# A change to a kernel

A Trainium2 kernel in raw Bass. Each change is traced through the code before it is run; then its result is given, and at the end why.

## The inputs

From the reference program:

~~~python
kernel_name = 'mk_sandwich_d1_jaxref_r4_263028'
_drawn_inputs = setup_inputs
def setup_inputs(seed: int=0):
    np.random.seed(seed)
    _w = jnp.asarray
    def _L0_attn_setup():
        import jax, jax.numpy as jnp
        import numpy as np
        B, S, DM = (2, 512, 512)
        H, KVH, HD = (16, 4, 128)
        REP = H // KVH
        ROPE_BASE = 10000.0
        EPS = 1e-06
        def _rope_tables(seq_len, dim):
            inv_freq = 1.0 / ROPE_BASE ** (jnp.arange(0, dim, 2, dtype=jnp.float32) / dim)
            t = jnp.arange(seq_len, dtype=jnp.float32)
            freqs = jnp.outer(t, inv_freq)
            emb = jnp.concatenate([freqs, freqs], -1)
            return (jnp.cos(emb), jnp.sin(emb))
        def _rotate_half(x):
            d = x.shape[-1] // 2
            return jnp.concatenate([-x[..., d:], x[..., :d]], axis=-1)
        key = jax.random.key(seed)
        k0, k1, k2, k3, k4 = jax.random.split(key, 5)
        w = lambda k, o, i: jax.random.normal(k, (o, i), jnp.float32) * (1.0 / np.sqrt(i))
        return {'x': jax.random.normal(k0, (B, S, DM), jnp.float32), 'Wq': w(k1, H * HD, DM), 'Wk': w(k2, KVH * HD, DM), 'Wv': w(k3, KVH * HD, DM), 'Wo': w(k4, DM, H * HD)}
    _L0_attn_in = _L0_attn_setup()
    def _L0_ffn_setup():
        import jax, jax.numpy as jnp
        import numpy as np
        def _sparsify_2to4(h):
            B, S, I = h.shape
            g = h.reshape(B, S, I // 4, 4)
            a = jnp.abs(g)
            _, idx = jax.lax.top_k(a, 2)
            pos = jnp.arange(4)
            mask = (pos == idx[..., 0:1]) | (pos == idx[..., 1:2])
            return (g * mask.astype(g.dtype)).reshape(B, S, I)
        key = jax.random.key(seed)
        k1, k2, k3, k4 = jax.random.split(key, 4)
        B, S, H, I = (4, 512, 512, 2048)
        x = jax.random.normal(k1, (B, S, H), dtype=jnp.float32)
        w_gate = jax.random.normal(k2, (H, I), dtype=jnp.float32) / np.sqrt(H)
        w_up = jax.random.normal(k3, (H, I), dtype=jnp.float32) / np.sqrt(H)
        w_down = jax.random.normal(k4, (I, H), dtype=jnp.float32) / np.sqrt(I)
        return {'x': x, 'w_gate': w_gate, 'w_up': w_up, 'w_down': w_down}
    _L0_ffn_in = _L0_ffn_setup()
    _d = {'L0_attn_x': _L0_attn_in['x'], 'L0_attn_Wq': _L0_attn_in['Wq'], 'L0_attn_Wk': _L0_attn_in['Wk'], 'L0_attn_Wv': _L0_attn_in['Wv'], 'L0_attn_Wo': _L0_attn_in['Wo'], 'L0_ffn_w_gate': _L0_ffn_in['w_gate'], 'L0_ffn_w_up': _L0_ffn_in['w_up'], 'L0_ffn_w_down': _L0_ffn_in['w_down']}
    _x0 = _d['L0_attn_x']
    _d['L0_attn_x'] = jax.random.normal(jax.random.fold_in(jax.random.key(seed), 1), (2, 1024, 512), dtype=_x0.dtype)
    del _x0
    return _d
def setup_inputs(seed=0):
    import zlib
    import numpy as np
    out = dict(_drawn_inputs(seed))
    spreads = {}
    factors = {}
    for name, (base, spread) in spreads.items():
        noise = np.random.default_rng([zlib.crc32(name.encode()), seed]).standard_normal(out[name].shape)
        drawn = base * np.exp(spread * noise) if base else spread * noise
        out[name] = jnp.asarray(drawn.astype(out[name].dtype))
    for name, factor in factors.items():
        out[name] = (out[name] * factor).astype(out[name].dtype)
    return out
~~~

## The kernel

This version passes the check below. Parts that the changes do not touch are left out, as marked.

~~~python
import math
from contextlib import ExitStack
import numpy as np
import concourse.bass as bass
from concourse import mybir
ALU = mybir.AluOpType
ACT = mybir.ActivationFunctionType
F32 = mybir.dt.float32
F32R = mybir.dt.float32r
BF16 = mybir.dt.bfloat16
P = 128
B, S, DM = 2, 1024, 512
# ... lines 13 to 15 left out
TT = S // P
# ... lines 17 to 19 left out
SLOTS = UNITS * 8
# ... lines 21 to 46 left out
def add_beat(y):
    n = down_beat(y)
    return n if n >= SLOTS or n < EDGE else n + 1
# ... lines 50 to 53 left out
def same_place(y):
    return max([i for i in range(y) if down_place(i) == down_place(y)], default=-1)
# ... lines 56 to 76 left out
def v_slot(i):
    b, c = i // TT, i % TT
    return 31 + c if b else c - 1 if c > 1 else -1
def value_at(s):
    return next((i for i in range(B * TT) if s >= 0 and v_slot(i) == s), None)
# ... lines 82 to 85 left out
JOBS = [(kind, b, t) for kind, b in (("in", 0), ("in", 1), ("res", 0), ("mid", 0), ("res", 1), ("mid", 1),
                                     ("out", 0), ("out", 1)) for t in range(TT)]
TURNS = [j for j in JOBS if j[0] in ("in", "mid")]
ADDS = [j for j in JOBS if j[0] in ("res", "out")]
ROWS = [j for j in JOBS[TT:-TT] if j[:2] != ("mid", 1)]
# ... lines 91 to 95 left out
def sum_tick(kind, b, t):
    if kind == "res":
        return tick_a(32 * b + 26 + t)
    return tick_f(65 + t if b else add_beat(24 + t) + (t == TT - 1))
# ... lines 100 to 115 left out
FIRST = JOBS[:TT]
def add_tick(job):
    return sum_tick(*job) + (2 if job in ENDING else 1)
LATER = JOBS[TT:-TT]
ENDING = JOBS[-TT:]
# ... lines 121 to 166 left out
    def wait_ge(self, semaphore, count):
        if count > self.passed.get(id(semaphore), 0):
            self.passed[id(semaphore)] = count
            self.engine.wait_ge(semaphore, count)
def build(nc, x, wq, wk, wv, wo, wg, wu, wd, cos_t, sin_t, causal, eye, x1, v_rest, s_keep, w_keep, out):
    with ExitStack() as ctx:
# ... lines 173 to 179 left out
        def sem(name):
            return ctx.enter_context(nc.semaphore(name))
# ... lines 182 to 188 left out
        Y = sb("y_acc", [P, TT, DM])
# ... lines 190 to 211 left out
        last_rows = over("last_rows", [P, TT, W], F32, place["x_hi"])
# ... lines 213 to 232 left out
        def pair_of(j):
            if j == 1:
                return psOD, Y[:, 0:2, :], Y[:, 2:4, :], Q[:, 1, :, :]
            return psQ, M1, M2, Q[:, j % 4, :, :]
        def pair_landed(gate, j):
            if j >= BY_DVE:
                gate.wait_ge(ld_xq, 64 * (j - BY_DVE + 1))
        def query_lows(gate, j):
            gate.wait_ge(dve_fl, 1)
            gate.wait_ge(pool_fl, j)
# ... lines 243 to 254 left out
                                              for c in (0, 2)]
        raw_t1, raw_t3 = scr[:, 9:11, :], scr[:, 11:13, :]
        raw_t2, raw_t4 = [stage[:, i:i + 2, :] for i in ((0, 2) if (len(PLAN) - 1) % RING_W > 1 else (2, 0))]
        gates = [scr[:, i, :] for i in (9, 10, 11)]
        least, most = [scr[:, 0, :], scr[:, 2, :]], [scr[:, 1, :], scr[:, 3, :]]
        second, least_23, most_23 = [scr[:, i, :] for i in (4, 5, 12)]
        c01h = [c01, c23]
        c23s, pws, qws, rrs = [msk[:, i, :] for i in range(2, 6)]
        m2s, m0s = m2_rows[:, :], qws
        def hid1(u, i, h):
            if i > 1:
                return stage[:, 2 * (i - 2) + h, :]
            return hid[:, 2 * i + h, :] if u % 2 else hid_0[i][:, h, :]
        def sum_raw(r):
            half, a = sum_place(r)
            return part[:, half, 2 * a:2 * a + 2, :]
        def sum_split(r):
            half, a = sum_place(r)
            return Xh[:, half, 2 * a:2 * a + 2, :], Xl[:, half, 2 * a:2 * a + 2, :]
        def down_weight(u, i):
            if u % 2 and (i < 3 or second_half(u)):
                return (Dh[i], Dl[i]) if i < 3 else (Kh[:, :], Kl[:, :])
            return Oh[:, i, :], Ol[:, i, :]
        def down_raw(u, i):
            return raw_odd[i][:, :] if u % 2 else raw_even[:, i, :]
        def bank(name):
            return ctx.enter_context(nc.psum_tensor(name, [P, W], F32))
        psS, psY, psSt = [bank(name) for name in ("bank_s", "bank_y", "bank_st")]
        psOD = ctx.enter_context(nc.psum_tensor("bank_od", [P, 2, W], F32))
        psO, psD = psOD[:, 0, :], psOD[:, 1, :]
        psQ = ctx.enter_context(nc.psum_tensor("bank_q", [P, 2, W], F32))
        psT = bank("bank_t")
        psG = [psQ[:, 0, :], psS[:, :]]
        psU = [psQ[:, 1, :], psT[:, :]]
        psX = [psY, psSt]
        gX, uX, gY, uY = psQ[:, 0, :], psQ[:, 1, :], psT[:, :], psSt[:, :]
        def value_bank(i):
            if i < 2:
                return (psY[:, :], psO)[i]
# ... lines 294 to 299 stand in the diff
            gate.wait_ge(dve_hl, 4 * d + i + 1)
        def hidden(d):
            return big_h[:, d % 2, :, :], big_l[:, d % 2, :, :]
        sums = psOD[:, :, 0:2 * VP].rearrange("p g (i d) -> p g i d", i=2)
        def turn_bank(k):
            if k < TT:
                return [psS, psO, psD, psY, psS, psY, psSt, psT][k]
            return psT if k < 3 * TT else psX[k % 2]
        ident_ld = sem("ident_ld")
        mask_ld = sem("mask_ld")
        tab_ld = [sem("tab_ld0"), sem("tab_ld1")]
        const_ok = sem("const_ok")
        dve_const = sem("dve_const")
        ld_w = [sem(f"ld_w{i}") for i in range(RING_W)]
        ld_in = [sem(f"ld_in{t}") for t in range(TT)]
        ld_row = [sem(f"ld_row{i}") for i in range(RING_R)]
        st_row = [sem(f"st_row{i}") for i in range(RING_R)]
        ld_mid = [sem(f"ld_mid{i}") for i in range(4)]
        ld_end = [sem(f"ld_end{t}") for t in range(TT)]
        st_end = sem("st_end")
        ld_xq = sem("ld_xq")
        act_wh = sem("act_wh")
        pool_wl = sem("pool_wl")
        dve_bn = sem("dve_bn")
        dve_var = sem("dve_var")
        dve_agg = sem("dve_agg")
        pool_rs = sem("pool_rs")
        pool_sh = sem("pool_sh")
        act_nm = sem("act_nm")
        dve_out = sem("dve_out")
        dve_nm = sem("dve_nm")
        pe_xt = sem("pe_xt")
        act_xh = sem("act_xh")
        dve_xl = sem("dve_xl")
        pool_add = sem("pool_add")
        pe_q, pe_k, pe_v = sem("pe_q"), sem("pe_k"), sem("pe_v")
        pe_kt = sem("pe_kt")
        pe_s, pe_pv, pe_st, pe_y = sem("pe_s"), sem("pe_pv"), sem("pe_st"), sem("pe_y")
        act_ke, act_kh, act_ktr = sem("act_ke"), sem("act_kh"), sem("act_ktr")
        act_v = sem("act_v")
        st_v = [sem("st_v0"), sem("st_v1")]
        ld_v = [sem("ld_v0"), sem("ld_v1")]
        act_qe, act_qh = sem("act_qe"), sem("act_qh")
        pe_at = sem("pe_at")
        act_st, act_ah, act_a = sem("act_st"), sem("act_ah"), sem("act_a")
        dve_q, dve_x, dve_f = sem("dve_q"), sem("dve_x"), sem("dve_f")
        dve_k1, dve_k2, dve_kx, dve_kf = sem("dve_k1"), sem("dve_k2"), sem("dve_kx"), sem("dve_kf")
        dve_s = sem("dve_s")
        dve_den, dve_share, dve_al, dve_y = [sem(n) for n in ("dve_den", "dve_share", "dve_al", "dve_y")]
        dve_fl, dve_kl = sem("dve_fl"), sem("dve_kl")
        pool_fl, pool_kl = sem("pool_fl"), sem("pool_kl")
        pe_g, pe_u, pe_d = sem("pe_g"), sem("pe_u"), sem("pe_d")
        ld_s = [sem(f"ld_s{i}") for i in range(4)]
        st_s = [sem(f"st_s{i}") for i in range(4)]
        dve_s1, dve_ss, act_ss, dve_sl = [sem(n) for n in ("dve_s1", "dve_ss", "act_ss", "dve_sl")]
        dve_t, act_t, pool_t = sem("dve_t"), sem("act_t"), sem("pool_t")
        ld_r = [sem(f"ld_r{i}") for i in range(RING)]
        st_k = [sem(f"st_k{i}") for i in range(8)]
        ld_d = [sem(f"ld_d{i}") for i in range(8)]
        act_d, pool_d = sem("act_d"), sem("pool_d")
        pe_gx, pe_ux = sem("pe_gx"), sem("pe_ux")
        act_n, act_s, act_aa = sem("act_n"), sem("act_s"), sem("act_aa")
        dve_cg, dve_cu, dve_hx = sem("dve_cg"), sem("dve_cu"), sem("dve_hx")
# ... lines 363 to 369 stand in the diff
                return Y[:, job[2], :]
            if job in ENDING:
                return last_rows[:, job[2], :]
            if job[:2] == ("mid", 1):
                return scr[:, 9 + job[2] % 4, :]
            return xr[:, ROWS.index(job) % RING_R, :]
        def rows_wait(gate, job):
            if job[0] == "in" and job[1] == 0:
                gate.wait_ge(ld_in[job[2]], 16)
            elif job in ENDING:
                gate.wait_ge(ld_end[job[2]], 16)
            elif job[:2] == ("mid", 1):
                gate.wait_ge(ld_mid[job[2] % 4], 16 * (job[2] // 4 + 1))
            else:
                i = ROWS.index(job)
                gate.wait_ge(ld_row[i % RING_R], 16 * (i // RING_R + 1))
        def split_wait(gate, piece):
            k = PIECE[piece]
            gate.wait_ge(pool_wl, k + 1)
        def halves(kind, b, t):
            return 2 * b + t // 4
        def dest(piece):
            kind, u, i = piece
            if kind == "v":
                return Xh[:, 3 - 2 * u, i, :], Xl[:, 3 - 2 * u, i, :]
            if kind == "d":
                return down_weight(u, i)
            if kind == "o":
                return Oh[:, i, :], Ol[:, i, :]
            i = {"q": i, "k": 4, "g": i, "u": 4 + i}[kind]
            return Wh[i], Wl[i]
        def sums_kept(gate, half):
            for buffer in ((0, 1) if half == 3 else (2, 3)):
                gate.wait_ge(st_s[buffer], 32 * sum(sum_buffer(r) == buffer for r in range(ROUNDS)))
        def hid1_free(gate, u, i, h):
            if i < 2 and u == NU + 1:
                gate.wait_ge(dve_hl, EDGE)
            elif i < 2 and u > NU + 1:
                gate.wait_ge(dve_hl, 4 * (2 * (u - 2) + h) + i + 1)
            elif i < 2:
                gate.wait_ge(pe_u, EDGE)
                gate.wait_ge(st_k[5 if i else 7], 32 * NU)
            elif u == NU:
                gate.wait_ge(pool_t, 4)
            else:
                gate.wait_ge(dve_hl, 4 * (2 * (u - 1) + h) + i + 1)
        @block.sync
        def _(sp):
# ... lines 418 to 459 left out
            def load_sums(r):
# ... lines 461 to 463 left out
                g.wait_ge(pe_v, B * TT)
# ... lines 465 to 498 left out
            def load_down(u, i):
                g.wait_ge(pe_d, 8 * u if (u, i) == (NU, 3) else 8 * (u - 1))
# ... lines 501 to 504 left out
            def store_last(t):
                if t < TT - 4:
                    g.wait_ge(pool_add, ADDS.index(("out", 1, t)) + 1)
# ... lines 508 to 510 left out
            def store_rows(job):
                kind, b, t = job
                i = ROWS.index(job)
                g.wait_ge(pool_add, ADDS.index(job) + 1)
# ... lines 515 to 526 left out
            def store_values(i):
                g.wait_ge(act_v, i + 1)
                sp.dma_start(v_rest[i // TT, i % TT, :, :], fresh[i % 2][:, P:W]).then_inc(st_v[i % 2], 16)
            def load_values(p, part):
# ... lines 531 to 534 left out
                for i in (TT * b + c, TT * b + c + 1):
# ... lines 536 to 542 left out
            def rows_in(t):
                sp.dma_start(Y[:, t, :], x[0, t * P:(t + 1) * P, :]).then_inc(ld_in[t], 16)
# ... lines 545 to 552 left out
            for t in range(4, TT):
# ... lines 554 to 570 left out
            for kind, i in TICKS:
# ... lines 572 to 600 left out
                if kind == "f":
                    for t in range(TT):
# ... lines 603 to 611 left out
                for job in at(tick, lambda j: sum_tick(*j) + 2, ADDS[:-TT]):
# ... lines 613 to 615 left out
                if tick == tick_f(SLOTS):
                    for t in range(TT):
# ... lines 618 to 642 left out
            g.wait_ge(st_end, 16 * TT)
        @block.tensor
        def _(pe):
# ... lines 646 to 650 left out
            def project(ps, i, half):
                for kk in range(KT):
                    c = slice(kk * P, (kk + 1) * P)
                    ins = three(ps, Wh[i][:, c], Wl[i][:, c], Xh[:, half, kk, :], Xl[:, half, kk, :],
                                kk == 0, kk == KT - 1)
                return ins
            def project_first():
                cuts = [slice(kk * P, (kk + 1) * P) for kk in range(KT)]
                left, right = slice(0, 2 * P), slice(2 * P, W)
                g.wait_ge(act_xh, 2)
                g.wait_ge(act_wh, 2)
                for i in range(2):
                    for kk, c in enumerate(cuts):
                        pe.matmul(psQ[:, i, left], Wh[i][:, c], Xh[:, 0, kk, left], start=kk == 0, stop=False,
                                  skip_group_check=True)
                g.wait_ge(act_xh, 4)
                for i in range(2):
                    for kk, c in enumerate(cuts):
                        pe.matmul(psQ[:, i, right], Wh[i][:, c], Xh[:, 0, kk, right], start=kk == 0, stop=False,
                                  skip_group_check=True)
                    split_wait(g, ("q", 0, i))
                    for kk, c in enumerate(cuts):
                        pe.matmul(psQ[:, i, :], Wl[i][:, c], Xh[:, 0, kk, :], start=False, stop=False,
                                  skip_group_check=True)
                    g.wait_ge(dve_xl, 4)
                    for kk, c in enumerate(cuts):
                        ins = pe.matmul(psQ[:, i, :], Wh[i][:, c], Xl[:, 0, kk, :], start=False, stop=kk == KT - 1,
                                        skip_group_check=True)
                    ins.then_inc(pe_q, 1)
            def turn(job):
                k = TURNS.index(job)
                ps = turn_bank(k)
                if job in FIRST[:4]:
                    g.wait_ge(dve_nm, JOBS.index(job) + 1)
                else:
                    g.wait_ge(act_nm, SCALED.index(job) + 1)
                if k < TT:
                    g.wait_ge(dve_xl, k - 3)
                elif k < 3 * TT:
                    g.wait_ge(dve_xl, k)
                else:
                    g.wait_ge(dve_xl, k - 1)
                    g.wait_ge(dve_yf, 12)
                    g.wait_ge(dve_y, SLOTS)
                    g.wait_ge(act_st, 7 * UNITS)
                xn = rows_of(job)
                for kk in range(KT):
                    ins = pe.transpose(ps[:, kk * P:(kk + 1) * P], xn[:, kk * P:(kk + 1) * P], ident[:, :])
                ins.then_inc(pe_xt, 1)
            def keys(p):
                split_wait(g, ("k", p // 2, 0))
                g.wait_ge(dve_xl, 4 * (p // 8 * 2 + p % 2 + 1))
                if p == 1:
                    g.wait_ge(dve_k2, 1)
                else:
                    g.wait_ge(act_ktr, p)
                    g.wait_ge(act_v, made[0])
                g.wait_ge(dve_xl, turned[0])
                project(psT[:, :], 4, p // 8 * 2 + p % 2).then_inc(pe_k, 1)
            def values(i):
                b, c, s = i // TT, i % TT, v_slot(i)
                half, t = 2 * b + c // 4, slice(c % 4 * P, c % 4 * P + P)
                g.wait_ge(dve_xl, 4 * (half + 1))
                if s >= 0 and s % 2 == 0:
                    g.wait_ge(dve_q, 3 * ((s + 4) // 2 + 1))
                elif s >= 0:
                    g.wait_ge(act_v, made[0])
                    g.wait_ge(dve_xl, turned[0])
                    if s % 4 == 1:
                        g.wait_ge(dve_k2, s // 4 + 2)
                    else:
                        g.wait_ge(act_ktr, s // 4 + 1)
                elif i == 1:
                    g.wait_ge(dve_q, 6)
                for kk in range(KT):
                    split_wait(g, ("v", b, kk))
                    wh, wl = dest(("v", b, kk))
                    ins = three(value_bank(i), Xh[:, half, kk, t], Xl[:, half, kk, t], wh, wl, kk == 0, kk == KT - 1)
                ins.then_inc(pe_v, 1)
                made[0] += 1
            turned, made = [0], [0]
            def turn_keys(p):
                g.wait_ge(dve_kf, p + 1)
                g.wait_ge(dve_xl, turned[0])
                if p:
# ... lines 736 to 763 left out
            def gate(n):
                u, p = n // 8, n // 4
                half = p // 8 * 2 + p % 2
                g.wait_ge(dve_xl, 4 * TT // 2 + 4 * (half + 1))
# ... lines 768 to 835 left out
            def slot_a(s):
# ... lines 837 to 841 left out
                if 0 <= m < SLOTS:
# ... lines 843 to 848 left out
                    else:
                        g.wait_ge(act_v, max(TT * (m // 32) + ms + 1, 2))
# ... lines 851 to 863 left out
                        g.wait_ge(act_st, 7 * u + ms)
                        pe.matmul(psSt[:, 0:VP], KTr[:, c, :], Vr[:, c, :], start=first, stop=True,
                                  skip_group_check=True).then_inc(pe_st, 1)
                if 0 <= s < SLOTS:
                    p, c = s // 4, s % 4
                    t = slice(c * P, (c + 1) * P)
                    g.wait_ge(dve_kl, 1)
                    g.wait_ge(pool_kl, p)
                    query_lows(g, 2 * p + 1)
                    g.wait_ge(dve_al, s - 1)
                    three(psS[:, :].rearrange("p (h t) -> p h t", h=4), Kh[:, t], Kl[:, t],
                          big_h[:, p % 2, :, t], big_l[:, p % 2, :, t], True, True).then_inc(pe_s, 1)
                if s % 8 != 1:
                    output(m2)
                    turn_quotients(s)
                if s % 4 == 3:
                    for job in jobs:
                        g.wait_ge(dve_k2, s // 4 + 2)
                        g.wait_ge(act_v, made[0])
                        turn(job)
                        turned[0] += 1
                if s % 4 == 0 and 0 < s < SLOTS:
                    turn_keys(s // 4)
                if s + 6 < SLOTS:
                    queries(s + 6)
                elif s == FREE:
                    gate(0)
                if s % 8 == 1:
                    turn_quotients(s)
                p = s // 4 + 1
                if 2 <= p < STEPS and s == k_slot(p):
                    keys(p)
                if value_at(s) is not None:
                    values(value_at(s))
                if s % 4 != 3:
                    for job in jobs:
                        g.wait_ge(dve_k2, s // 4 + 2)
                        turn(job)
                        turned[0] += 1
            def down(y):
# ... lines 904 to 910 stand in the diff
                    g.wait_ge(act_s, 4 * QUADS - 1)
                elif y == SLOTS - 3:
                    g.wait_ge(dve_hx, 4 * QUADS - 1)
                elif y == SLOTS - 2:
                    g.wait_ge(dve_cg, 3 * QUADS)
                elif y == SLOTS - 1:
                    g.wait_ge(dve_cu, 3 * QUADS)
                for i in range(4):
                    low_landed(g, d, i)
                    if second_half(y // 8):
                        g.wait_ge(pool_d, 4 * (y // 8 - NU) + i + 1)
                    else:
                        split_wait(g, ("d", y // 8, i))
                    wh, wl = down_weight(y // 8, i)
                    ins = three(down_bank(y), hidden(d)[0][:, i, ts * P:(ts + 1) * P],
                                hidden(d)[1][:, i, ts * P:(ts + 1) * P], wh, wl, i == 0, i == 3)
                ins.then_inc(pe_d, 1)
            def slot_f(n):
                tick = tick_f(n)
                if n < EDGE:
                    u, p, j = n // 8, n // 4, n % 4
                    half = p // 8 * 2 + p % 2
                    if n > 0:
                        gate(n)
                    for y in downs_at(n):
                        down(y)
                    split_wait(g, ("u", u, j))
                    g.wait_ge(dve_h, n - 1)
                    g.wait_ge(act_ktr, STEPS)
                    project(psU[n % 2], 4 + j, half).then_inc(pe_u, 1)
                elif n < SLOTS:
                    k, beat = quad_of(n)
                    (products_12, products_67, products_5, products_34)[beat](k)
                for job in at(tick, lambda j: turn_tick(*j), TURNS):
                    turn(job)
                if n >= EDGE:
                    for y in downs_at(n):
                        down(y)
            def warm(count):
                for _ in range(count):
# ... lines 951 to 962 left out
            turned[0] = TT
# ... lines 964 to 977 left out
        def _(act):
            g = Gate(act)
            copy = nc.scalar.copy
            def split_x(job):
# ... lines 982 to 986 left out
                if half in (1, 3) and job[1] + (job[0] == "mid") == 1:
                    g.wait_ge(pe_v, TT * (B if half == 1 else 1))
                if job[0] == "mid" and job[1]:
                    sums_kept(g, half)
                copy(Xh[:, half, :, t * P:(t + 1) * P],
                     turn_bank(k)[:, :].rearrange("p (c t) -> p c t", c=KT)).then_inc(act_xh, 1)
            def split(k):
# ... lines 994 to 1003 left out
                elif kind == "d":
                    g.wait_ge(pe_d, 8 * u - (0 if i == 3 else 8))
# ... lines 1006 to 1013 left out
                elif i == 1:
                    g.wait_ge(st_v[0], 16 * TT)
                    g.wait_ge(st_v[1], 16 * TT)
                else:
                    g.wait_ge((pe_s, pe_pv)[i - 2], SLOTS)
                copy(dest(PLAN[k][0])[0], stage[:, k % RING_W, :]).then_inc(act_wh, 1)
            def take_values(i):
                b, c = i // TT, i % TT
# ... lines 1022 to 1027 left out
                copy(Vr[:, c % 4, 0:P], value_bank(i)[:, 0:P])
                copy(fresh[i % 2][:, P:W], value_bank(i)[:, P:W]).then_inc(act_v, 1)
            def turned_split(p):
                g.wait_ge(pe_kt, p + 1)
                copy(KTr[:, :, :].rearrange("p c d -> p (c d)"), turned_keys_bank(p)[:, :]).then_inc(act_ktr, 1)
# ... lines 1033 to 1035 left out
            def key_split(p):
                g.wait_ge(dve_kf, p + 1)
                g.wait_ge(pe_s, 4 * p)
                copy(Kh[:, :], xk).then_inc(act_kh, 1)
# ... lines 1040 to 1047 left out
            def query_split(j):
# ... lines 1049 to 1051 left out
                copy(big_h[:, p % 2, 2 * (j % 2):2 * (j % 2) + 2, :], pair_of(j)[3]).then_inc(act_qh, 1)
            def normalise(job):
                rows = Y[:, job[2], :] if job in ADDS else rows_of(job)
# ... lines 1055 to 1058 left out
            def slot_a(s):
# ... lines 1060 to 1068 left out
                if 0 <= m < SLOTS:
                    u, ms = m // 8, m % 8
                    if ms < 7:
                        g.wait_ge(pe_pv, m + 1)
                        g.wait_ge(pe_st, 7 * u + ms + 1)
                        copy(St[:, :], psSt[:, 0:VP]).then_inc(act_st, 1)
# ... lines 1075 to 1086 left out
                if 0 <= m < SLOTS:
                    g.wait_ge(pe_at, m + 1)
                    g.wait_ge(pe_y, 4 * m)
                    copy(Ah[:, :, :].rearrange("p h t -> p (h t)"), psS[:, :]).then_inc(act_ah, 1)
# ... lines 1091 to 1103 left out
            def split_sums(r):
                g.wait_ge(dve_ss, r + 1)
                g.wait_ge(st_s[sum_buffer(r)], 32 * sum_uses(r))
                copy(sum_split(r)[0], sum_raw(r)).then_inc(act_ss, 1)
            def cast_t(n):
                to, of, count = ((T1, raw_t1, 5), (T3, raw_t3, 6), (T2, raw_t2, 8), (T4, raw_t4, 10))[n]
                g.wait_ge(dve_t, count)
                g.wait_ge(pe_u, EDGE if n > 1 else EDGE - 4)
                copy(to[0], of).then_inc(act_t, 1)
            def split_down(u, i):
                g.wait_ge(ld_d[4 * (u % 2) + i], 16 * ((u - NU) // 2 + 1))
                copy(down_weight(u, i)[0], down_raw(u, i)).then_inc(act_d, 1)
            def silu(k, i):
                if i == 2:
                    g.wait_ge(pe_gx, 6 * k + 5)
                    g.wait_ge(dve_hx, 4 * k + 1)
                    act.activation(gates[0], gX, ACT.Silu).then_inc(act_s, 1)
                else:
                    g.wait_ge(dve_cg, 3 * k + (1, 2, 0, 3)[i])
                    act.activation(gates[(0, 1, 0, 2)[i]], gates[(0, 1, 0, 2)[i]], ACT.Silu).then_inc(act_s, 1)
            def keep_sums(k, i):
                u, h = NU + k // 2, i // 2
                row = 2 * (k % 2) + (i > 0)
                g.wait_ge(pe_gx, 6 * k + (1, 3, 4)[i])
                g.wait_ge(dve_hx, 4 * k - (1, 0, 2)[i])
                g.wait_ge(pe_at, SLOTS)
                g.wait_ge(pe_pv, SLOTS)
                g.wait_ge(pool_t, 2)
                copy(gates[(0, 2, 1)[i]], gX).then_inc(act_n, 1)
                if i == 1 and k > 1:
                    split_hidden(2 * (NU + k // 2 - 1) + k % 2, range(2))
                hid1_free(g, u, row, h)
                g.wait_ge(pe_ux, 6 * k + (1, 3, 4)[i])
                copy(hid1(u, row, h), uX).then_inc(act_n, 1)
            def absolute(v, i, h):
                r, u = pair_number(v, i, h), NU + v
                g.wait_ge(dve_hx, 8 * v + 4 * i + 4)
                g.wait_ge(dve_kp, 2 * (v - 1) + h + 1 if i == 0 else 2 * v + h)
                g.wait_ge(dve_rank, EDGE // 4)
# ... lines 1143 to 1148 stand in the diff
                    g.wait_ge(pe_d, 4 * (d - 1))
                    copy(hidden(d)[0][:, i, :], hid1(d // 2, i, d % 2)).then_inc(act_hh, 1)
            def slot_f(n):
                tick = tick_f(n)
                for job in at(tick - 1, lambda j: turn_tick(*j), TURNS):
                    split_x(job)
                for k in pieces_at(tick, "d"):
                    split(k)
                for r in range(ROUNDS):
                    if SUM_AT[r] + 1 == n:
                        split_sums(r)
                if 1 <= n <= EDGE:
                    i = (n - 1) % 4
                    g.wait_ge(dve_h, n)
                    g.wait_ge(dve_rank, (n - 1) // 4)
                    act.activation(ab[:, i, :], hid[:, i, :], ACT.Abs).then_inc(act_ab, 1)
                if n < EDGE:
                    g.wait_ge(pe_g, n + 1)
                    g.wait_ge(dve_h, n)
                    act.activation(sg, psG[n % 2], ACT.Silu).then_inc(act_sg, 1)
                for job in at(tick, norm_tick, SCALED[:-1]):
                    if job[0] == "mid":
                        normalise(job)
                if n == EDGE:
                    cast_t(2)
                    keep_sums(0, 0)
                if n % 4 == 0 and 4 <= n <= EDGE:
                    d = n // 4 - 1
                    for i in range(4):
                        g.wait_ge(dve_hs, 4 * d + i + 1)
# ... lines 1179 to 1184 stand in the diff
                    k, beat = quad_of(n)
                    v, late = k // 2, k % 2
                    if beat == 0:
                        if not late and v:
                            absolute(v - 1, 1, 0)
                        if k:
                            keep_sums(k, 0)
                        silu(k, 0)
                        if late:
                            absolute(v, 0, 1)
                    if beat == 1:
                        keep_sums(k, 1)
                        if v:
                            split_hidden(2 * (NU + v - 1) + late, range(2, 4))
                    if beat == 2:
                        if n == EDGE + 2:
                            cast_t(3)
                        keep_sums(k, 2)
                        silu(k, 1)
                        if late:
                            absolute(v, 0, 0)
                        elif v:
                            absolute(v - 1, 1, 1)
                    if beat == 3:
                        silu(k, 2)
                        silu(k, 3)
                if n == SLOTS:
                    absolute(NU - 1, 1, 0)
                    split_hidden(STEPS - 2)
                if n == SLOTS + 1:
                    absolute(NU - 1, 1, 1)
                    split_hidden(STEPS - 1)
                for u in DOWN_AT:
                    for i in range(4):
                        if DOWN_AT[u][i] == n:
                            split_down(u, i)
                for job in at(tick, norm_tick, SCALED[:-1]):
                    if job[0] != "mid":
                        normalise(job)
# ... lines 1224 to 1228 left out
            split_x(FIRST[2])
            split_x(FIRST[3])
            split(2)
            split(3)
            for job in FIRST[4:6]:
                normalise(job)
            split(4)
            split(5)
            for job in FIRST[6:]:
                normalise(job)
            split(6)
            for job in FIRST[4:]:
                split_x(job)
            split(7)
            query_terms(0)
            split(8)
            query_split(0)
            key_terms(0)
            query_terms(1)
            key_split(0)
            take_values(0)
            query_split(1)
            take_values(1)
            for k in range(9, OPEN):
                split(k)
            turned_split(0)
            for kind, i in TICKS:
                if kind == "a":
                    slot_a(i)
                else:
                    slot_f(i)
        @block.vector
        def _(dve):
            g = Gate(dve)
            def source(job):
                return Y[:, job[2], :] if job[0] in ("res", "out") else rows_of(job)
            def variance(job):
                kind, b, t = job
                q = JOBS.index(job)
# ... lines 1268 to 1274 stand in the diff
                    g.wait_ge(pool_sh, SCALED.index(job) - 3)
                dve.bn_stats(stat[q % 4], source(job)).then_inc(dve_bn, 1)
                g.wait_ge(dve_bn, q + 1)
                dve.bn_aggr(mv[q % 4], stat[q % 4]).then_inc(dve_agg, 1)
                g.wait_ge(dve_agg, q + 1)
                dve.tensor_scalar(mv[q % 4][:, 1:2], mv[q % 4][:, 1:2], EPS_LN, None, ALU.add).then_inc(dve_var, 1)
            def normalise(job):
                q = JOBS.index(job)
                g.wait_ge(dve_var, q + 1)
                g.wait_ge(pool_rs, q + 1)
                dve.tensor_scalar(source(job), source(job), mv[q % 4][:, 0:1], rstd[q % 4],
                                  ALU.subtract, ALU.mult).then_inc(dve_nm, 1)
            def split_x(job):
                k = TURNS.index(job)
                half, t = halves(*job), job[2] % 4
                g.wait_ge(act_xh, k + 1)
                if job[0] == "mid" and job[1]:
                    sums_kept(g, half)
                dve.tensor_tensor(Xl[:, half, :, t * P:(t + 1) * P],
                                  turn_bank(k)[:, :].rearrange("p (c t) -> p c t", c=KT),
                                  Xh[:, half, :, t * P:(t + 1) * P].bitcast(F32), ALU.subtract).then_inc(dve_xl, 1)
            def rotate(j):
                banks, part, turned, _ = pair_of(j)
                a = j // 2 % 2
                g.wait_ge(tab_ld[a], 32)
                g.wait_ge(pe_q, 2 * j + 2)
                if j == 1:
                    g.wait_ge(pe_xt, 4)
                elif j > 1:
                    pair_landed(g, pair_before(j))
                    g.wait_ge(dve_f, pair_before(j) + 1)
                dve.tensor_tensor(part, banks[:, :, :], cosb[:, a:a + 1, :].to_broadcast([P, 2, W]),
                                  ALU.mult).then_inc(dve_q, 1)
                dve.tensor_tensor(turned[:, 1, :], banks[:, 0, :], sinb[:, a, :], ALU.mult).then_inc(dve_q, 1)
                dve.scalar_tensor_tensor(turned[:, 0, :], banks[:, 1, :], -1.0, sinb[:, a, :],
                                         ALU.mult, ALU.mult).then_inc(dve_q, 1)
            def rotate_sum(j):
                _, part, turned, _ = pair_of(j)
                g.wait_ge(dve_q, 3 * (j + 1))
                dve.scalar_tensor_tensor(part, part, 1.0, turned, ALU.add, ALU.add).then_inc(dve_x, 1)
# ... lines 1315 to 1342 left out
            def slot_a(s):
# ... lines 1344 to 1375 left out
                if 0 <= m2 < SLOTS:
                    b, kv, t = m2 // 32, m2 // 8 % 4, m2 % 8
                    g.wait_ge(pe_y, 4 * (m2 + 1))
                    if kv == 0:
                        if b == 0:
                            g.wait_ge(pe_xt, t + 1)
                        else:
                            g.wait_ge(pool_add, t + 1)
                        dve.tensor_copy(Y[:, t, :], psY[:, :]).then_inc(dve_y, 1)
                    else:
                        dve.tensor_tensor(Y[:, t, :], psY[:, :], Y[:, t, :], ALU.add).then_inc(dve_y, 1)
# ... lines 1387 to 1488 left out
                dve.tensor_scalar(pws, pws, -1.0, 1.0, ALU.mult, ALU.add).then_inc(dve_kt, 1)
                g.wait_ge(dve_kt, own + 6)
                dve.tensor_tensor(c01h[h], c01h[h], rrs, ALU.is_lt).then_inc(dve_kt, 1)
                dve.tensor_tensor(c23s, c23s, pws, ALU.is_lt).then_inc(dve_kt, 1)
            def keep_rows(v, h):
                own, u = 8 * (2 * v + h), NU + v
                g.wait_ge(dve_kt, own + 8)
                for i, m in enumerate((m0s, c01h[h], m2s, c23s)):
                    dve.tensor_tensor(hid1(u, i, h), hid1(u, i, h), m, ALU.mult).then_inc(dve_hs, 1)
            def hidden_lows(v, h):
                d = 2 * (NU + v) + h
                for i in range(4):
                    g.wait_ge(act_hh, 4 * d + i + 1)
                    dve.tensor_tensor(hidden(d)[1][:, i, :], hid1(NU + v, i, h), hidden(d)[0][:, i, :].bitcast(F32),
                                      ALU.subtract).then_inc(dve_hl, 1)
            def gate_sum(k, i):
                to = gates[i]
                g.wait_ge(act_n, 6 * k + (1, 5, 3)[i])
                g.wait_ge(pe_gx, 6 * k + (2, 4, 6)[i])
                dve.tensor_tensor(to, to, gY, ALU.add).then_inc(dve_cg, 1)
            def up_sum(k, i):
                to = hid1(NU + k // 2, 2 * (k % 2) + (i > 0), i % 2)
                g.wait_ge(act_n, 6 * k + (2, 6, 4)[i])
                g.wait_ge(pe_ux, 6 * k + (2, 4, 6)[i])
                dve.tensor_tensor(to, to, uY, ALU.add).then_inc(dve_cu, 1)
            def gated(k, i):
                u, row = NU + k // 2, 2 * (k % 2)
                g.wait_ge(act_s, 4 * k + i + 1)
                if i == 2:
                    hid1_free(g, u, row, 1)
                    g.wait_ge(pe_ux, 6 * k + 5)
                    dve.tensor_tensor(hid1(u, row, 1), uX, gates[0], ALU.mult).then_inc(dve_hx, 1)
                else:
                    to = hid1(u, row + (i > 0), i % 2 if i < 2 else 0)
                    g.wait_ge(dve_cu, 3 * k + (1, 2, 0, 3)[i])
                    dve.tensor_tensor(to, to, gates[(0, 1, 0, 2)[i]], ALU.mult).then_inc(dve_hx, 1)
            def add_down(y):
                b, t, first = y // 32, y % 8, y // 8 % 4 == 0
                g.wait_ge(pe_d, y + 1)
                if first:
# ... lines 1529 to 1534 stand in the diff
                g.wait_ge(act_nm, SCALED.index(job) + 1)
# ... lines 1536 to 1542 stand in the diff
                    g.wait_ge(pe_u, n)
                    g.wait_ge(act_sg, n)
                    if d >= 0:
                        low_landed(g, d, i)
                    dve.tensor_tensor(hid[:, i, :], psU[(n - 1) % 2], sg, ALU.mult).then_inc(dve_h, 1)
                for job in at(tick - 1, lambda j: turn_tick(*j), TURNS):
                    split_x(job)
                for r in range(ROUNDS):
                    if SUM_AT[r] + 1 == n:
                        sum_low(r)
                if n % 4 == 3 and n < EDGE:
                    pair(0, c01, n - 1).then_inc(dve_self, 1)
                if n % 4 == 0 and 4 <= n <= EDGE:
                    pair(1, c23, n).then_inc(dve_self, 1)
                    if n == EDGE:
                        gate_sum(0, 0)
                        up_sum(0, 0)
                if n < EDGE:
                    for y in downs:
                        add_down(y)
                if n % 4 == 0 and 4 <= n <= EDGE:
                    keep_two(n // 4 - 1)
                    first_lows(n // 4 - 1, range(2 if n < EDGE else 4))
                if n % 4 == 1 and 4 < n < EDGE:
                    first_lows(n // 4 - 1, range(2, 4))
                if EDGE < n <= SLOTS and n % 4 == 0:
                    gated((n - EDGE) // 4 - 1, 3)
                if EDGE <= n < SLOTS:
                    k, beat = quad_of(n)
                    v, late = k // 2, k % 2
                    if beat == 0:
                        if v and not late:
                            pair_1(v - 1, 1, 0)
                        elif v:
                            keep_masks(v - 1, 1)
                        if k:
                            gate_sum(k, 0)
                        for y in downs:
                            add_down(y)
# ... lines 1582 to 1585 left out
                    if beat == 1:
                        gated(k, 0)
                        for y in downs:
# ... lines 1589 to 1596 left out
                    if beat == 2:
                        gate_sum(k, 1)
                        for y in downs:
# ... lines 1600 to 1603 left out
                    if beat == 3:
                        gated(k, 1)
                        for y in downs:
# ... lines 1607 to 1612 left out
                if n == SLOTS:
                    pair_1(NU - 1, 1, 0)
                    add_down(downs[0])
                    keep_masks(NU - 1, 0)
                    for y in downs[1:4]:
# ... lines 1618 to 1620 left out
                    for y in downs[4:]:
# ... lines 1622 to 1627 left out
                if n > SLOTS:
                    for y in downs:
# ... lines 1630 to 1637 left out
                for job in at(tick, lambda j: add_tick(j) - 1, ENDING[-1:]):
                    q, sums_of = JOBS.index(job), Y[:, job[2], :]
                    g.wait_ge(dve_var, q + 1)
                    dve.tensor_scalar(sums_of, sums_of, mv[q % 4][:, 0:1], None, ALU.subtract).then_inc(dve_nm, 1)
                for job in at(tick, lambda j: add_tick(j) - 1, ENDING[-1:]):
# ... lines 1643 to 1647 left out
                    dve.scalar_tensor_tensor(rows_of(job), Y[:, job[2], :], rstd[q % 4], rows_of(job), ALU.mult,
# ... lines 1649 to 1693 left out
        def _(pool):
# ... lines 1695 to 1713 left out
            def add(job):
                rows_wait(g, job)
                g.wait_ge(act_nm, SCALED.index(job) + 1)
                pool.tensor_tensor(rows_of(job), rows_of(job), Y[:, job[2], :], ALU.add).then_inc(pool_add, 1)
# ... lines 1718 to 1792 left out
def kernel(L0_attn_x, L0_attn_Wq, L0_attn_Wk, L0_attn_Wv, L0_attn_Wo,
# ... lines 1794 to 1824 left out
    args.append(nc.dram_tensor("v_rest", (B, TT, P, W - P), F32, kind="Internal").ap())
# ... lines 1826 to 1831 left out
~~~

## The check

Each version is built for the chip and then run in the instruction-level simulator with its race detector on. The run must end, and the outputs must be finite and agree with the reference within bounds. A version can fail by a data race, a semaphore race, a deadlock, NaN or inf, wrong values, a read of memory that it has not written, or a refusal by the build. The simulator fills memory that was never written with NaN and refuses most reads of bytes that still belong to an earlier tile.

## Change 1, to the kernel above

~~~diff
--- before.py
+++ after.py
@@ -294,6 +294,11 @@
             return psT[:, :] if v_slot(i) % 2 else psQ[:, 1, :]
         def turned_keys_bank(p):
             return psT if p else psSt
+        def down_summed(gate, y):
+            if y < TT:
+                gate.wait_ge(act_yf, y + 1)
+            else:
+                gate.wait_ge(dve_yf, y - TT + 1)
         def down_bank(y):
             return (psO, psD, psY[:, :], psS[:, :], gX, uX, gY, uY)[down_place(y)]
         def low_landed(gate, d, i):
@@ -363,7 +368,7 @@
         dve_pr, dve_kp, dve_kt = sem("dve_pr"), sem("dve_kp"), sem("dve_kt")
         act_sg, act_ab, act_hh = sem("act_sg"), sem("act_ab"), sem("act_hh")
         dve_h, dve_self, dve_rank, dve_hs, dve_hl = [sem(n) for n in ("dve_h", "dve_self", "dve_rank", "dve_hs", "dve_hl")]
-        dve_yf = sem("dve_yf")
+        dve_yf, act_yf = sem("dve_yf"), sem("act_yf")
         block = ctx.enter_context(nc.Block())
         def rows_of(job):
             if job[0] == "in" and job[1] == 0:
@@ -904,7 +909,8 @@
                 d, ts = y // 4, y % 4
                 g.wait_ge(act_a, 4 * SLOTS)
                 g.wait_ge(dve_y, SLOTS)
-                g.wait_ge(dve_yf, same_place(y) + 1)
+                if same_place(y) >= 0:
+                    down_summed(g, same_place(y))
                 if down_place(y) == 3:
                     g.wait_ge(act_sg, EDGE)
                 if y == SLOTS - 4:
@@ -1143,6 +1149,10 @@
                 act.activation(least_23 if i else least[h], hid1(u, 2 * i, h), ACT.Abs)
                 g.wait_ge(dve_pr, r)
                 act.activation(second, hid1(u, 2 * i + 1, h), ACT.Abs).then_inc(act_aa, 1)
+            def first_down(y):
+                g.wait_ge(pe_d, y + 1)
+                g.wait_ge(pool_add, TT + y + 1)
+                copy(Y[:, y, :], down_bank(y)).then_inc(act_yf, 1)
             def split_hidden(d, rows=range(4)):
                 for i in rows:
                     g.wait_ge(dve_hs, 4 * d + i + 1)
@@ -1179,6 +1189,9 @@
                         copy(hidden(d)[0][:, i, :], hid[:, i, :]).then_inc(act_hh, 1)
                 for k in pieces_at(tick, "gu"):
                     split(k)
+                for y in range(TT):
+                    if add_beat(y) == n:
+                        first_down(y)
                 if n in (28, 29):
                     cast_t(n - 28)
                 if EDGE <= n < SLOTS:
@@ -1268,7 +1281,7 @@
                 if kind == "res":
                     g.wait_ge(dve_y, 32 * b + 24 + t + 1)
                 elif kind == "out":
-                    g.wait_ge(dve_yf, 32 * b + 24 + t + 1)
+                    down_summed(g, 32 * b + 24 + t)
                 else:
                     rows_wait(g, job)
                 if job in SCALED[4:]:
@@ -1529,6 +1542,8 @@
                     g.wait_ge(pool_add, 8 + 8 * b + t + 1)
                     dve.tensor_copy(Y[:, t, :], down_bank(y)).then_inc(dve_yf, 1)
                 else:
+                    if y < 2 * TT:
+                        g.wait_ge(act_yf, t + 1)
                     dve.tensor_tensor(Y[:, t, :], down_bank(y), Y[:, t, :], ALU.add).then_inc(dve_yf, 1)
             def add_last(job):
                 rows_wait(g, job)
@@ -1536,7 +1551,7 @@
                 dve.tensor_tensor(rows_of(job), rows_of(job), Y[:, job[2], :], ALU.add).then_inc(dve_out, 1)
             def slot_f(n):
                 tick = tick_f(n)
-                downs = [y for y in range(SLOTS) if add_beat(y) == n]
+                downs = [y for y in range(TT, SLOTS) if add_beat(y) == n]
                 stats = at(tick, stat_tick, LATER + ENDING)
                 if 1 <= n <= EDGE:
                     i, d = (n - 1) % 4, (n - 1) // 4 - 1
~~~

### Trace

1. The hunks in order.
   - `down_summed(gate, y)` is new: y below TT=8 waits `act_yf` at y+1, any other y waits `dve_yf` at y-7.
   - Semaphore `act_yf` is added.
   - PE `down`: the bank-reuse wait now goes through `down_summed`, guarded by `same_place(y) >= 0`.
   - ACT `first_down(y)` is new: it copies `down_bank(y)` (PSUM) to `Y[:, y, :]` and increments `act_yf`.
   - ACT `slot_f` calls `first_down` at `add_beat(y) == n`, for y 0..7.
   - DVE `variance` for "out" jobs waits through `down_summed`.
   - DVE `add_down`: for y<16 it waits `act_yf >= t+1` before accumulating.
   - DVE `slot_f`: `downs` now starts at y=8.

2. Constants. `add_down` uses `y // 32` and `y // 8 % 4`, so there are 32 downs per batch and SLOTS=64. The calls at n == SLOTS reach v=NU-1 with u=NU+v, the last of 8 units, so NU=4. The half-0/1 path covers n below EDGE, which is 32 beats.

3. Operand legality of `first_down`. ACT reads an fp32 [128, 512] PSUM bank and writes fp32 SBUF, both of which the Trainium skill's PSUM page allows for ScalarE. The bank is covered by `g.wait_ge(pe_d, y + 1)`. Rows y of `Y` held the res-1 sum. The pool's read of them is covered by `pool_add >= TT + y + 1`, and y=0 gives 9 while y=7 gives 16, matching the DVE's former `8 + 8*b + t + 1` at b=0.

4. Could ACT stall on `pool_add` because its own res-1 normalise comes later in its queue? `sum_tick("res", 1, t)` is `tick_a(58 + t)`, in the attention phase. Down y=0 needs hidden d=0, whose `keep_two(0)` is at DVE beat 4 of the later phase. The precise normalise tick is left out, but those jobs' adds are scheduled before that beat, so the suspicion gets no support.

5. The accumulate at y=8. DVE reads `Y[:, 0, :]`, written by ACT's y=0 copy. `act_yf >= 1` closes this, and y=15 waits for 8. At y=16 the t=0 row was last written by DVE itself at y=8, eight adds earlier, and ACT is no longer a writer. For y=32 `first` holds and DVE copies as before, waiting on `pool_add`.

6. PSUM reuse. `down(y)` with a previous user below 8 waits `act_yf` for that user; with a previous user of 8 or above it waits `dve_yf >= same - 7`. DVE's sequence is y=8,9,..., so its count after y is y-7. For y=63 that is 56, a value it reaches. When there is no previous user, the old wait value was 0. These renumbered waits agree.

7. `variance` for "out" uses 24+t and 56+t, giving `dve_yf` 17..24 and 49..56. Those counts also agree.

8. Every other printed wait on `dve_yf` must be checked against the renumbering. PE `turn`, for k >= 24 (the mid-1 rows, into psY and psSt), has `g.wait_ge(dve_yf, 12)`, and no hunk touches it. Before the change count 12 meant downs 0..11 summed. After it, count 12 is reached by y=19, so downs 8..19 must be summed. Data safety only gets stronger: any psY user up to 11 is covered, and the ACT-read ones are covered transitively through `act_yf`. What remains is whether the wait can be met where it stands.

9. Earliest possible beat for y=19. It belongs to d=4. `keep_two(4)` and `first_lows(4, range(2))` run at DVE beat 20, and `first_lows(4, range(2, 4))` at beat 21. `down(19)` waits `low_landed` for i=3, `dve_hl >= 20`, which comes from beat 21. PE emits `downs_at(n)` in beat n before that beat's up projection. DVE beat 21 begins by waiting `pe_u >= 21`, which beat 20's projection supplies. So `down(19)` cannot sensibly stand before about beat 21, and the DVE add follows it.

10. Where do the mid-1 turns stand? `turn_tick` is left out, but consumers bound it. `cast_t(0)` is at ACT beat 28 and `cast_t(1)` at 29, waiting `dve_t` 5 and 6; these are sums of the batch-1 transposed rows, which need `split_x` of them first. There are eight turns, k=24..31, alternating over only two banks `psX[k % 2]`, with `split_x` on ACT and DVE one tick after each turn. `rows_of` gives mid-1 only four scr slots. At one turn per beat, eight of them ending by beat 26 or 27 must start around beat 19 or 20. The old constant 12 fits such a start: y=11 is in d=2, lows at beat 13, and is summed a few beats later.

11. Following a start at beat 19: PE reaches `turn(("mid", 1, 0))` and waits for `dve_yf` 12. DVE can sum y=19 only after `pe_d >= 20`, which comes from `down(19)`, later in PE's own queue. DVE also stops at `g.wait_ge(pe_u, n)` for the next beat, because PE issues no further projection. ACT then stops at `pe_g`. Nothing else increments `dve_yf`, so the cycle PE turn → DVE add 19 → PE down 19 is closed.

12. Can the schedule escape it? Only if every mid-1 turn stands behind down 19 in PE's own queue, packing eight turns through two banks into two or three beats before the T sums. The exact tick function is hidden, so this stays possible but tight.

13. Weighing. The new ACT copy, its bank waits and the Y handover are all ordered. The one mismatch is the literal 12 in `turn`, which now asks for eight further downs and very likely asks for one that PE has yet to issue. No race or wrong value precedes it, since the stale count only over-waits. The forecast is a deadlock.

Verdict before the run: it deadlocks (chance of passing: 14 in 100).

### Result

The version deadlocked.

~~~text
DeadlockException: Deadlock detected!
simulate(): machine quiescent with 43 timeline(s) still parked — deadlock:
  core 0 I-11672: parked on SemWait { wait: SyncWait { sync_type: semaphore, id: 149, ant_name: Some("act_xh"), wait_mode: sem_ge_imm, wait_value: Some(25), wait_reg: None }, receive_overhead_ns: 11 }
  core 0 I-13255: parked on SemWait { wait: SyncWait { sync_type: semaphore, id: 138, ant_name: Some("act_wh"), wait_mode: sem_ge_imm, wait_value: Some(116), wait_reg: None }, receive_overhead_ns: 35 }
  core 0 I-5599: parked on SemWait { wait: SyncWait { sync_type: semaphore, id: 250, ant_name: Some("dve_yf"), wait_mode: sem_ge_imm, wait_value: Some(12), wait_reg: None }, receive_overhead_ns: 29 }
[cut]
~~~

## Trying a fix

Steps 8 and 11 found this. The parked `dve_yf` 12 is `turn`'s literal in PE; `act_xh` 25 is DVE's `split_x` at k=24. The owner of `act_wh` 116 and the cut remainder stay open. Downs 0 to 11 now mean `act_yf` 8 plus `dve_yf` 4.

~~~diff
--- before.py
+++ after.py
@@ -696,5 +696,6 @@
                 else:
                     g.wait_ge(dve_xl, k - 1)
-                    g.wait_ge(dve_yf, 12)
+                    g.wait_ge(act_yf, TT)
+                    g.wait_ge(dve_yf, 12 - TT)
                     g.wait_ge(dve_y, SLOTS)
                     g.wait_ge(act_st, 7 * UNITS)
~~~

The two counts restore the old meaning, downs 0 to 11 evacuated, so PE no longer asks for down 19. The `act_yf` wait is needed because `dve_yf` 4 proves only four ACT copies. ACT's eighth copy belongs to an earlier beat than down 11's sum, so no new cycle is likely. A left-out wait on the old numbering, or a later fault in the handover that the deadlock hid, remains the risk; it looks small. Chance of passing: 87 in 100.

The patched version passed the check.

The run confirms that waiting for downs 0 to 11 ends the deadlock; the patched version was not run on a chip. The change stays whole, and the old ordering is given back. "The `act_yf` wait is needed" and "proves only four ACT copies" are not shown: bank-reuse waits in `down` may imply later copies, depending on the left-out `down_place`. The forecast's "earlier beat" also guesses at left-out code.

## Why change 1 failed

An in-order stream cannot wait for an increment that depends on its own later instructions. The rule comes from the code and the message. Before the change, one engine counted all the sums, so the literal named downs that PE had already issued when it reached `turn`. The Trainium skill's page on debugging hangs names unsatisfiable semaphore waits as a cause of hangs, so a chip would likely hang too (not run).

The trace in hindsight. Step 8 decided it: the untouched literal now asks for y=19.

Step 11 is false in where DVE stops. "DVE also stops at `g.wait_ge(pe_u, n)` for the next beat": PE's projection in the turn's beat precedes `turn`, so for a turn in beat n the count n+1 that DVE's beat n+1 needs is already there. DVE stops in `split_x` instead. "ACT then stops at `pe_g`" is doubtful: ACT's `slot_f` runs `split_x` before that wait, so it likely stops there.

Steps 10 to 12 rested on the left-out `turn_tick`; step 10's start beat of 19 or 20 was a guess. The result settles step 12's doubt: the schedule does not escape. The passing run of the patched version bears out that the stale literal alone closed the cycle.

To carry over. When part of a semaphore's increments moves to another engine and the count is renumbered, recompute every remaining literal wait on it, and check that the new count can be reached without any instruction that stands after that wait in the waiting engine's own stream.
